# A change to a kernel

A Trainium2 kernel in Tile for eight cores. Each change is traced through the code before it is run; then its result is given, and at the end why.

## The inputs

From the reference program:

~~~python
kernel_name = 'mk_adj_resnorm_d4_adj_r2_aa1e63'
~~~

The reference program's inputs, by name, type and shape, before any split over the cores:

~~~text
x: bfloat16 [2048, 256]
adj: bfloat16 [2048, 2048]
L0_gnn_W: bfloat16 [8, 256, 32]
L0_gnn_b: bfloat16 [8, 32]
L1_gnn_W: bfloat16 [256, 1024]
L1_gnn_a: bfloat16 [4, 512, 1]
L2_gnn_W1: bfloat16 [512, 256]
L2_gnn_b1: bfloat16 [256]
L2_gnn_W2: bfloat16 [512, 256]
L2_gnn_b2: bfloat16 [256]
L3_gnn_W: bfloat16 [256, 256]
~~~

## The kernel

This version passes the check below.

~~~python
from contextlib import contextmanager
import concourse.bass as bass
from concourse import mybir
from concourse.masks import make_identity
BF = mybir.dt.bfloat16
F32 = mybir.dt.float32
ACTF = mybir.ActivationFunctionType
ALU = mybir.AluOpType
ENG = mybir.EngineType
CL = 20.0
LEAD = 2
DVE_TT = (7, 11)
WM = (16, (2, 6), (2, 6), (4, 12))
def input_shard_spec():
    return {"adj": (("core_a", "core_b", "hbm"), None)}
def kernel(tc, ins, outs):
    nc = tc.nc
    out = outs[0]
    groups = [list(range(8))]
    x, adj = ins["x"], ins["adj"]
    W0, b0 = ins["L0_gnn_W"], ins["L0_gnn_b"]
    W1, a1 = ins["L1_gnn_W"], ins["L1_gnn_a"]
    W2a, b2a, W2b, b2b = ins["L2_gnn_W1"], ins["L2_gnn_b1"], ins["L2_gnn_W2"], ins["L2_gnn_b2"]
    W3 = ins["L3_gnn_W"]
    with tc.sbuf_pool(name="sb", bufs=1) as sb, tc.sbuf_pool(name="wk", bufs=2) as wk, \
            tc.psum_pool(name="ps", bufs=1) as ps, \
            tc.manual_schedule(engines={ENG.PE, ENG.DVE, ENG.Activation, ENG.Pool}):
        def bank_a(shape, dt=F32):
            return ps.tile(shape, dt, name="pa", tag="a", bufs=4)
        def bank_t(shape, dt=BF):
            return ps.tile(shape, dt, name="pt", tag="t", bufs=2)
        def bank_y():
            return ps.tile([128, 256], F32, name="py", tag="y", bufs=2)
        a16 = sb.tile([16, 128], BF, name="a16")
        W1_sb = [sb.tile([128, 1024], BF, name=f"W1_sb{k}") for k in range(2)]
        adj_sb = [sb.tile([128, 2, 512], BF, name=f"adj_sb{g}") for g in range(4)]
        x_all = [sb.tile([128, 2, 2, 256], BF, name=f"x_all{g}") for g in range(4)]
        x_own = sb.tile([128, 2, 256], BF, name="x_own")
        W0_sb = [sb.tile([128, 8, 32], BF, name=f"W0_sb{k}") for k in range(2)]
        bias = sb.tile([128, 3, 256], BF, name="bias")
        nc.gpsimd.memset(bias[:], 0.0)
        W2a_sb = sb.tile([128, 4, 256], BF, name="W2a_sb")
        W2b_sb = sb.tile([128, 4, 256], BF, name="W2b_sb")
        W3_sb = sb.tile([128, 2, 256], BF, name="W3_sb")
        adjv = adj[:, :].rearrange("(p b) j -> p b j", b=2)
        xv = x[:, :].rearrange("(r p f) d -> p r f d", r=8, p=128)
        nc.sync.dma_start(out=a16[:], in_=a1[:, :, :].flatten().rearrange("(q d) -> q d", d=128))
        pid = nc.sync.partition_id()
        for g in range(4):
            nc.sync.dma_start(out=adj_sb[g][:], in_=adjv[:, :, g * 512:(g + 1) * 512])
        for g in range(4):
            if g == 2:
                for kc in range(2):
                    nc.sync.dma_start(out=W1_sb[kc][:], in_=W1[kc * 128:(kc + 1) * 128, :])
            if g == 3:
                for kc in range(2):
                    nc.sync.dma_start(out=W0_sb[kc][:], in_=W0[:, kc * 128:(kc + 1) * 128, :].rearrange("h k e -> k h e"))
            nc.sync.dma_start(out=x_all[g][:], in_=xv[:, 2 * g:2 * g + 2])
            if g == 0:
                for n, bsrc in enumerate((b0[:, :].flatten(), b2a[:], b2b[:])):
                    nc.sync.dma_start(out=bias[0:1, n], in_=bsrc.unsqueeze(0))
        nc.sync.dma_start(out=x_own[:], in_=x[bass.ds(pid * 256, 256), :].rearrange("(p f) d -> p f d", f=2))
        nc.scalar.preload_act_table_set("natural_log_exp_and_others")
        ident = sb.tile([128, 128], BF, name="ident")
        make_identity(nc, ident[:])
        junk = sb.tile([128, 512], BF, name="junk")
        nc.vector.memset(junk[:], 0.0)
        ones = sb.tile([128, 128], BF, name="ones")
        nc.vector.memset(ones[:], 1.0)
        eps = sb.tile([128, 1], F32, name="eps")
        nc.vector.memset(eps[:], 1e-5)
        nm256 = sb.tile([128, 128], BF, name="nm256")
        nc.vector.memset(nm256[:], -1.0 / 256)
        one1 = sb.tile([128, 1], F32, name="one1")
        nc.vector.memset(one1[:], 1.0)
        identp = sb.tile([128, 2, 256], BF, name="identp")
        nc.gpsimd.memset(identp[:], 0.0)
        for b in range(2):
            nc.gpsimd.tensor_copy(identp[:, b, b * 128:(b + 1) * 128], ident[:])
        X1 = [sb.tile([128, 142], F32, name=f"X1own{b}") for b in range(2)]
        X1b = [X1[b][:].bitcast(BF) for b in range(2)]
        x1 = [X1b[b][:, 0:256] for b in range(2)]
        E1f = [sb.tile([128, 8, 142], F32, name=f"E1_{b}") for b in range(2)]
        E1 = [E1f[b][:].bitcast(BF) for b in range(2)]
        XH = sb.tile([128, 3, 2, 131], F32, name="XH")
        XHb = XH[:].bitcast(BF)
        EH32 = [None] + [sb.tile([128, 8, 2, 131], F32, name=f"EH{h}") for h in range(1, 4)]
        EH = [None] + [EH32[h][:].bitcast(BF) for h in range(1, 4)]
        nc.gpsimd.memset(XHb[:, :, :, 256:258], 0.0)
        for b in range(2):
            nc.gpsimd.memset(X1[b][:], 0.0)
            nc.gpsimd.memset(X1b[b][:, 256:257], 4.0)
        e2_own = sb.tile([128, 2, 256], BF, name="e2_own")
        e3_own = sb.tile([128, 2, 256], BF, name="e3_own")
        e4_own = sb.tile([128, 2, 256], BF, name="e4_own")
        o_own = sb.tile([128, 2, 256], BF, name="o_own")
        E2 = [sb.tile([128, 8, 256], BF, name=f"E2_{b}") for b in range(2)]
        E3 = [sb.tile([128, 8, 256], BF, name=f"E3_{b}") for b in range(2)]
        E4 = [sb.tile([128, 8, 256], BF, name=f"E4_{b}") for b in range(2)]
        EO = [sb.tile([128, 8, 256], BF, name=f"EO_{b}") for b in range(2)]
        adjT = sb.tile([128, 16, 2, 128], BF, name="adjT")
        eaT = [[sb.tile([128, 4, 256], BF, name=f"eaT{f}_{q}") for q in range(2)] for f in range(2)]
        def warm(n, width=256, early=False):
            pt = bank_y() if early else bank_t([128, 512], F32)
            for _ in range(n):
                nc.tensor.matmul(pt[:, 0:width], lhsT=junk[:, 0:128], rhs=junk[:, 0:width], start=True, stop=True)
        def agg_mm(accs, src, n, c, extra):
            for dc in range(2):
                nc.tensor.matmul(accs[dc][:], lhsT=src[:, dc * 128:(dc + 1) * 128],
                                 rhs=adjT[:, c].rearrange("p a i -> p (a i)"),
                                 start=(n == 0 and not extra), stop=(n == 15))
        def evac_agg(accs):
            res = wk.tile([128, 2, 256], BF, name="aggT0", bufs=1)
            nc.scalar.copy(res[:, 0], accs[0][:])
            nc.vector.tensor_copy(res[:, 1], accs[1][:])
            return res
        def agg_half(accs, E, f, b, first):
            for r in range(8):
                for dc in range(2):
                    nc.tensor.matmul(accs[b][dc][:], lhsT=E[f][:, r, dc * 128:(dc + 1) * 128], rhs=adjT[:, 2 * r + f, b],
                                     start=(first and f == 0 and r == 0), stop=(f == 1 and r == 7))
        def stats(src):
            st = wk.tile([128, 6], F32, name="st", bufs=4)
            mv = wk.tile([128, 2], F32, name="mv", bufs=4)
            nc.vector.bn_stats(st[:], src)
            nc.vector.bn_aggr(mv[:], st[:])
            return mv
        def rsq(mv):
            rs = wk.tile([128, 1], F32, name="rs", bufs=4)
            nc.scalar.activation(rs[:], mv[:, 1:2], ACTF.Abs_reciprocal_sqrt, bias=eps[:])
            return rs
        def ln_apply(dst, src, mv, rs):
            nc.vector.tensor_scalar(dst, src, mv[:, 0:1], rs[:], ALU.subtract, ALU.mult)
        def transpose_own(dst, src, b):
            pt = bank_t([128, 2, 128])
            for dc in range(2):
                nc.tensor.transpose(pt[:, dc], src[:, b, dc * 128:(dc + 1) * 128], ident[:])
            nc.vector.tensor_copy(dst[:, :, b * 128:(b + 1) * 128], pt[:])
        def adj_tr(g):
            pt = bank_t([128, 4, 2, 128])
            for c in range(4):
                r, f = (4 * g + c) // 2, c % 2
                for b in range(2):
                    nc.tensor.transpose(pt[:, c, b], adj_sb[g][:, b, (r % 2) * 256 + f:(r % 2) * 256 + 256:2], ident[:])
            nc.vector.tensor_copy(adjT[:, 4 * g:4 * g + 4], pt[:])
            for f in range(2):
                nc.scalar.activation(eaT[f][g // 2][:, 2 * (g % 2):2 * (g % 2) + 2],
                                     adjT[:, 4 * g + f:4 * g + 4:2].rearrange("p r a i -> p r (a i)"), ACTF.Exp)
        accs = [bank_a([128, 256]) for _ in range(2)]
        def agg0(g):
            for c in range(4 * g, 4 * g + 4):
                agg_mm(accs, x_all[g][:, (c // 2) % 2, c % 2], c, c, False)
        warm(12, early=True)
        for g in range(4):
            adj_tr(g)
            if g < 2:
                warm(2, early=True)
        aT = sb.tile([128, 16], BF, name="aT")
        bT = sb.tile([128, 2], F32, name="bT")
        pt = bank_t([128, 16])
        nc.tensor.transpose(pt[:], a16[:], ident[0:16, 0:16])
        nc.vector.tensor_copy(aT[:], pt[:])
        agg0(0)
        pt = bank_t([128, 2, 128])
        for dc in range(2):
            nc.tensor.transpose(pt[:, dc], bias[:, 0, dc * 128:(dc + 1) * 128], ident[:])
        nc.vector.tensor_copy(bT[:], pt[:, :, 0])
        agg0(1)
        W1T = sb.tile([128, 2, 8, 128], BF, name="W1T")
        for kc in range(2):
            pt = bank_t([128, 8, 128])
            for q in range(8):
                nc.tensor.transpose(pt[:, q], W1_sb[kc][:, q * 128:(q + 1) * 128], ident[:])
            (nc.vector.tensor_copy if kc else nc.scalar.copy)(W1T[:, kc], pt[:])
        pw = bank_a([128, 2, 4, 2])
        pm = bank_t([128, 8], F32)
        Wa = sb.tile([128, 2, 8], BF, name="Wa")
        Wac = sb.tile([128, 2, 8], BF, name="Wac")
        def wa_mm():
            for kc in range(2):
                for h in range(4):
                    for dc in range(2):
                        nc.tensor.matmul(pw[:, kc, h], lhsT=W1T[:, kc, 2 * h + dc],
                                         rhs=aT[:, 4 * h + dc:4 * h + 4:2], start=(dc == 0), stop=(dc == 1))
            nc.vector.tensor_copy(Wa[:].rearrange("p c (s h) -> p c s h", s=2), pw[:].rearrange("p c h s -> p c s h"))
        W0f = [W0_sb[kc][:].rearrange("p h e -> p (h e)") for kc in range(2)]
        W0T = sb.tile([128, 2, 2, 128], BF, name="W0T")
        Wz = sb.tile([128, 2, 8], BF, name="Wz")
        xbT = sb.tile([128, 2, 256], BF, name="xbT")
        agg0(2)
        wa_mm()
        pt = bank_t([128, 2, 2, 128])
        for kc in range(2):
            for dc in range(2):
                nc.tensor.transpose(pt[:, dc, kc], W0f[kc][:, dc * 128:(dc + 1) * 128], ident[:])
        nc.scalar.copy(W0T[:], pt[:])
        for kc in range(2):
            nc.tensor.matmul(pm[:], lhsT=nm256[:], rhs=Wa[:, kc], start=(kc == 0), stop=(kc == 1))
        for kc in range(2):
            nc.vector.tensor_tensor(Wac[:, kc], Wa[:, kc], pm[:], ALU.add)
        agg0(3)
        aggT = evac_agg(accs)
        pz = bank_a([128, 2, 8])
        for kc in range(2):
            for dc in range(2):
                nc.tensor.matmul(pz[:, kc], lhsT=W0T[:, dc, kc], rhs=Wac[:, dc], start=(dc == 0), stop=(dc == 1))
        ptx = bank_t([128, 2, 2, 128])
        for dc in range(2):
            for b in range(2):
                nc.tensor.transpose(ptx[:, dc, b], x_own[:, b, dc * 128:(dc + 1) * 128], ident[:])
        nc.vector.tensor_copy(Wz[:], pz[:])
        for dc in range(2):
            nc.scalar.activation(xbT[:, dc], ptx[:, dc].rearrange("p b i -> p (b i)"), ACTF.Identity, bias=bT[:, dc:dc + 1])
        ys = [bank_y() for _ in range(2)]
        for b in range(2):
            nc.tensor.matmul(ys[b][:], lhsT=ident[:], rhs=x_own[:, b], start=True, stop=False)
            nc.tensor.matmul(ys[b][:], lhsT=ones[:], rhs=bias[:, 0], start=False, stop=False)
            for kc in range(2):
                nc.tensor.matmul(ys[b][:], lhsT=aggT[:, kc, b * 128:(b + 1) * 128], rhs=W0f[kc], start=False, stop=(kc == 1))
        psd = bank_a([128, 2, 8])
        for b in range(2):
            rows = slice(b * 128, (b + 1) * 128)
            for kc in range(2):
                nc.tensor.matmul(psd[:, b], lhsT=aggT[:, kc, rows], rhs=Wz[:, kc], start=(kc == 0), stop=False)
            for dc in range(2):
                nc.tensor.matmul(psd[:, b], lhsT=xbT[:, dc, rows], rhs=Wac[:, dc], start=False, stop=(dc == 1))
        sdc = sb.tile([128, 2, 8], F32, name="sdc")
        sdr = [X1[b][:, 130:138] for b in range(2)]
        vp = [X1[b][:, 138:142] for b in range(2)]
        shl = sb.tile([128, 2, 2, 4], BF, name="shl")
        x1T = sb.tile([128, 2, 256], BF, name="x1T")
        r_bc = sb.tile([128, 4, 256], BF, name="r_bc")
        s_bc = sb.tile([128, 4, 256], F32, name="s_bc")
        dl = sb.tile([128, 8], F32, name="dl")
        dl01 = sb.tile([128, 8], F32, name="dl01")
        nmr = sb.tile([128, 1], F32, name="nmr")
        with tc.collective(replica_groups=groups, shared_outs=[t[:] for t in (*E1f, *EH32[1:])], sems=5) as cc:
            def send(k, dst, src):
                inc = cc.remote_dma_broadcast_einops(dst, src, remote_sem=cc.sems[k], repeat="R p f -> S p R f")
                cc.wait_inc(cc.sems[k], inc, acquire=[dst])
            stt = []
            for b in range(2):
                st = wk.tile([128, 6], F32, name="st", bufs=4)
                mv = wk.tile([128, 2], F32, name="mv", bufs=4)
                nc.vector.bn_stats(st[:], ys[b][:])
                nc.vector.bn_aggr(mv[:], st[:])
                stt.append([mv, wk.tile([128, 1], F32, name="lv", bufs=4), wk.tile([128, 1], F32, name="rs", bufs=4)])
            def rstd(b):
                mv, lv, rs = stt[b]
                nc.scalar.activation(lv[:], mv[:, 1:2], ACTF.Ln, bias=eps[:])
                nc.scalar.activation(rs[:], lv[:], ACTF.Exp, scale=-0.5)
            rstd(0)
            rstd(1)
            def x1_apply(b):
                mv, lv, rs = stt[b]
                if b == 0:
                    nc.vector.tensor_scalar(x1[0], ys[0][:], mv[:, 0:1], rs[:], ALU.subtract, ALU.mult)
                else:
                    nc.scalar.activation(x1[1], ys[1][:], ACTF.Identity, bias=nmr[:], scale=rs[:])
            for b in range(2):
                mv, lv, rs = stt[b]
                nc.vector.tensor_scalar(sdr[b], psd[:, b], rs[:], None, ALU.mult)
                if b == 1:
                    nc.vector.tensor_scalar(nmr[:], mv[:, 0:1], rs[:], -1.0, ALU.mult, ALU.mult)
                nc.vector.tensor_scalar(sdc[:, b], sdr[b], CL, -CL, ALU.min, ALU.max)
                nc.scalar.activation(X1[b][:, 129:130], sdc[:, b, 4:5], ACTF.Exp)
                nc.scalar.activation(vp[b], sdc[:, b, 4:8], ACTF.Exp, scale=0.01)
                x1_apply(b)
                send(b, E1f[b][:], X1[b][:])
            nc.vector.tensor_copy(shl[:, :, 0], sdc[:, :, 0:4])
            nc.vector.tensor_tensor(shl[:, :, 1], sdc[:, :, 0:4], shl[:, :, 0], ALU.subtract)
            warm(8)
            dg = bank_t([128, 2], F32)
            for b in range(2):
                for c in range(16):
                    nc.tensor.matmul(dg[:, b:b + 1], lhsT=adjT[:, c, b], rhs=ones[:, 0:1], start=(c == 0), stop=(c == 15))
            prs = []
            def s_rows(hp):
                pr = bank_a([128, 2, 256])
                for hh in range(2):
                    for b in range(2):
                        for lo in range(2):
                            nc.tensor.matmul(pr[:, hh, b * 128:(b + 1) * 128],
                                             lhsT=shl[:, b, lo, 2 * hp + hh:2 * hp + hh + 1].to_broadcast([128, 128]),
                                             rhs=ident[:], start=(lo == 0), stop=(lo == 1))
                nc.scalar.activation(r_bc[:, 2 * hp:2 * hp + 2], pr[:], ACTF.Exp, scale=0.99)
                return pr
            def head_rows(h):
                for b in range(2):
                    ph = bank_a([128, 256])
                    for dc in range(2):
                        nc.tensor.matmul(ph[:], lhsT=x1T[:, dc, b * 128:(b + 1) * 128],
                                         rhs=W1_sb[dc][:, h * 256:(h + 1) * 256], start=(dc == 0), stop=(dc == 1))
                    nc.scalar.activation(XHb[:, h - 1, b, 0:256], ph[:], ACTF.Copy, scale=vp[b][:, h:h + 1])
                send(1 + h, EH32[h][:].rearrange("p r f c -> p r (f c)"), XH[:, h - 1].rearrange("p f c -> p (f c)"))
            pr = s_rows(0)
            for b in range(2):
                pt = bank_t([128, 2, 128])
                for dc in range(2):
                    nc.tensor.transpose(pt[:, dc], x1[b][:, dc * 128:(dc + 1) * 128], ident[:])
                nc.vector.tensor_copy(x1T[:, :, b * 128:(b + 1) * 128], pt[:])
            for b in range(2):
                nc.vector.tensor_copy(XH[:, :, b, 130:131], sdc[:, b, 5:8].unsqueeze(2))
                nc.vector.tensor_scalar(XHb[:, :, b, 256:257], vp[b][:, 1:4].unsqueeze(2), 4.0, None, ALU.mult)
                nc.scalar.activation(XH[:, :, b, 129:130], sdc[:, b, 5:8].unsqueeze(2), ACTF.Exp, scale=0.99)
            head_rows(1)
            nc.scalar.copy(s_bc[:, 0:2], pr[:])
            y1 = [bank_y() for _ in range(2)]
            y1p = sb.tile([128, 2, 256], F32, name="y1p")
            for b in range(2):
                nc.tensor.matmul(y1[b][:], lhsT=ident[:], rhs=x1[b], start=True, stop=False)
            dinv = sb.tile([128, 2], F32, name="dinv")
            Ps, pos, atts = {}, {}, {}
            def produce(t):
                h, g = t // 4, t % 4
                f, r0 = g // 2, (4 * g) % 8
                if t == 2:
                    nc.vector.tensor_scalar(dl[:], E1f[1][:, :, 134], CL, -CL, ALU.min, ALU.max)
                    nc.vector.tensor_scalar(dl01[:], dl[:], 0.01, None, ALU.mult)
                P = Ps[t] = wk.tile([128, 4, 256], BF, name="P", bufs=8)
                for k in (1, 2, 3, 0):
                    r = r0 + k
                    if k == 1 and t >= 2:
                        tmp = wk.tile([128, 256], F32, name="tmp", bufs=4)
                        if h == 0:
                            nc.scalar.activation(tmp[:], s_bc[:, h], ACTF.Relu, bias=dl[:, r:r + 1])
                            nc.scalar.activation(P[:, k], tmp[:], ACTF.Exp, scale=0.99, bias=dl01[:, r:r + 1])
                        else:
                            nc.scalar.activation(tmp[:], s_bc[:, h], ACTF.Relu, bias=EH32[h][:, r, f, 130:131])
                            nc.scalar.activation(P[:, k], tmp[:], ACTF.Exp, scale=0.99)
                    elif h == 0:
                        nc.vector.tensor_scalar(P[:, k], r_bc[:, h], E1f[f][:, r, 129:130], E1f[f][:, r, 138:139], ALU.mult, ALU.max)
                    else:
                        nc.vector.tensor_scalar(P[:, k], r_bc[:, h], EH32[h][:, r, f, 129:130], 1.0, ALU.mult, ALU.max)
                    if k == 3:
                        nc.vector.tensor_tensor(P[:, 2:4], P[:, 2:4], eaT[f][r0 // 4][:, 2:4], ALU.mult)
                eng = nc.vector if t in DVE_TT else nc.gpsimd
                eng.tensor_tensor(P[:, 0:2], P[:, 0:2], eaT[f][r0 // 4][:, 0:2], ALU.mult)
            def mm_units(units):
                for b in range(2):
                    for t, k in units:
                        att_mm(t, k, b)
            def att_mm(t, k, b):
                h, g = t // 4, t % 4
                f, r0 = g // 2, (4 * g) % 8
                if h not in pos:
                    pos[h] = [bank_a([128, 257]) for _ in range(2)]
                nc.tensor.matmul(pos[h][b][:], lhsT=Ps[t][:, k, b * 128:(b + 1) * 128],
                                 rhs=E1[f][:, r0 + k, 0:257] if h == 0 else EH[h][:, r0 + k, f, 0:257],
                                 start=(g == 0 and k == 2), stop=(g == 3 and k == 1))
            def recip(h, b):
                rz = wk.tile([128, 1], F32, name="rz", bufs=4)
                nc.vector.reciprocal(rz[:], pos[h][b][:, 256:257])
                return rz
            def epilogue(h):
                att = atts[h] = wk.tile([128, 2, 256], BF, name="att")
                for b in range(2):
                    rz = recip(h, b)
                    nc.scalar.activation(att[:, b], pos[h][b][:, 0:256], ACTF.Copy, scale=rz[:])
            def tail_tr():
                att = atts[0]
                attT = atts["T"] = wk.tile([128, 2, 2, 128], BF, name="attT", bufs=1)
                pt = bank_t([128, 2, 2, 128])
                for b in range(2):
                    for dc in range(2):
                        nc.tensor.transpose(pt[:, b, dc], att[:, b, dc * 128:(dc + 1) * 128], ident[:])
                nc.scalar.copy(attT[:], pt[:])
            def tail_mm(h):
                for b in range(2):
                    if h == 0:
                        for dc in range(2):
                            nc.tensor.matmul(y1[b][:], lhsT=atts["T"][:, b, dc], rhs=W1_sb[dc][:, 0:256], start=False, stop=False)
                    else:
                        nc.tensor.matmul(y1[b][:], lhsT=ident[:], rhs=atts[h][:, b], start=False, stop=(h == 2))
            for t in range(16 + LEAD):
                if t == 1:
                    head_rows(2)
                if t == 2:
                    pr = s_rows(1)
                    nc.scalar.copy(s_bc[:, 2:4], pr[:])
                if t == 4:
                    head_rows(3)
                if t < 16:
                    produce(t)
                if t == 5:
                    for wt, src in ((W2a_sb, W2a), (W2b_sb, W2b), (W3_sb, W3)):
                        nc.gpsimd.memset(wt[:, 0, 0:2], 0.0)
                        nc.sync.dma_start(out=wt[:], in_=src[:, :].rearrange("(c k) n -> k c n", k=128))
                    nc.scalar.activation(dinv[:], dg[:], ACTF.Ln, bias=one1[:])
                    nc.scalar.activation(dinv[:], dinv[:], ACTF.Exp, scale=-0.5)
                if t == 15:
                    nc.scalar.preload_act_table_set("abs_reciprocal_sqrt_and_small")
                c = t - LEAD
                if c >= 0:
                    if c == 15:
                        tail_mm(2)
                        mm_units([(15, 2), (15, 3), (14, 0), (14, 1), (15, 0), (15, 1)])
                    else:
                        mm_units([(c, 2), (c, 3)])
                        if c > 0:
                            mm_units([(c - 1, 0), (c - 1, 1)])
                    if c in (4, 8, 12):
                        epilogue(c // 4 - 1)
                    if c == 7:
                        tail_tr()
                    if c == 9:
                        tail_mm(0)
                    if c == 11:
                        tail_mm(1)
        y1f = sb.tile([128, 2, 256], F32, name="y1f")
        mvs, rss = [None] * 2, [None] * 2
        for b in range(2):
            nc.scalar.copy(y1p[:, b], y1[b][:])
        def last_head(b):
            rz = recip(3, b)
            nc.vector.scalar_tensor_tensor(y1f[:, b], pos[3][b][:, 0:256], rz[:], y1p[:, b], ALU.mult, ALU.add)
        def nbias(mv, rs):
            nb = wk.tile([128, 1], F32, name="nb", bufs=4)
            nc.vector.tensor_scalar(nb[:], mv[:, 0:1], rs[:], -1.0, ALU.mult, ALU.mult)
            return nb
        def own_T(dst, src, b):
            pt = bank_t([128, 2, 128])
            for dc in range(2):
                nc.tensor.transpose(pt[:, dc], src[:, b, dc * 128:(dc + 1) * 128], ident[:])
            nc.scalar.copy(dst[:, :, b * 128:(b + 1) * 128], pt[:])
        @contextmanager
        def exchange(Es, own):
            with tc.collective(replica_groups=groups, shared_outs=[o[:] for o in Es], sems=len(Es)) as cc:
                def send(b):
                    inc = cc.remote_dma_broadcast_einops(Es[b][:], own[:, b], remote_sem=cc.sems[b], repeat="R p f -> S p R f")
                    cc.wait_inc(cc.sems[b], inc, acquire=[Es[b][:]])
                yield send
        x2T = sb.tile([128, 2, 256], BF, name="x2T")
        hT = sb.tile([128, 2, 256], BF, name="hT")
        xh = sb.tile([128, 2, 256], F32, name="xh")
        y3 = sb.tile([128, 2, 256], F32, name="y3")
        x3f = sb.tile([128, 2, 256], F32, name="x3f")
        y4 = sb.tile([128, 2, 256], F32, name="y4")
        z4 = sb.tile([128, 2, 256], F32, name="z4")
        with exchange(E2, e2_own) as send:
            warm(WM[0])
            last_head(0)
            mvs[0] = stats(y1f[:, 0])
            rss[0] = rsq(mvs[0])
            last_head(1)
            ln_apply(e2_own[:, 0], y1f[:, 0], mvs[0], rss[0])
            send(0)
            mvs[1] = stats(y1f[:, 1])
            rss[1] = rsq(mvs[1])
            ln_apply(e2_own[:, 1], y1f[:, 1], mvs[1], rss[1])
            send(1)
        def conv(E, own, ownT, W, nb, warms, after):
            accs = [[bank_a([128, 128]) for _ in range(2)] for _ in range(2)]
            ys = [bank_y() for _ in range(2)]
            for b in range(2):
                own_T(ownT, own, b)
            warm(warms[0])
            for b in range(2):
                nc.tensor.matmul(ys[b][:], lhsT=ones[:], rhs=bias[:, nb], start=True, stop=False)
                for dc in range(2):
                    nc.tensor.matmul(ys[b][:], lhsT=ownT[:, dc, b * 128:(b + 1) * 128], rhs=W[:, dc], start=False, stop=False)
            warm(warms[1])
            def fin(b):
                res = wk.tile([128, 2, 128], BF, name="aggT")
                nc.scalar.copy(res[:, 0], accs[b][0][:])
                nc.vector.tensor_copy(res[:, 1], accs[b][1][:])
                for dc in range(2):
                    nc.tensor.matmul(ys[b][:], lhsT=res[:, dc], rhs=W[:, 2 + dc], start=False, stop=(dc == 1))
            for f in range(2):
                for b in range(2):
                    agg_half(accs, E, f, b, True)
                    if f == 1 and b == 1:
                        fin(0)
                        after(0, ys[0])
            fin(1)
            after(1, ys[1])
        with exchange(E3, e3_own) as send:
            def after(b, y):
                nc.vector.tensor_scalar(e3_own[:, b], y[:], 0.0, None, ALU.max)
                send(b)
            conv(E2, e2_own, x2T, W2a_sb, 1, WM[1], after)
        for b in range(2):
            nc.vector.tensor_tensor(xh[:, b], e3_own[:, b], e2_own[:, b], ALU.add)
        with exchange(E4, e4_own) as send:
            def after(b, y):
                nc.vector.scalar_tensor_tensor(y3[:, b], y[:], 0.0, xh[:, b], ALU.max, ALU.add)
                mv = mvs[b] = stats(y3[:, b])
                rs = rss[b] = rsq(mv)
                rd = wk.tile([128, 1], F32, name="rd")
                nc.vector.tensor_tensor(rd[:], rs[:], dinv[:, b:b + 1], ALU.mult)
                ln_apply(e4_own[:, b], y3[:, b], mv, rd)
                send(b)
            conv(E3, e3_own, hT, W2b_sb, 2, WM[2], after)
        for b in range(2):
            ln_apply(x3f[:, b], y3[:, b], mvs[b], rss[b])
        accs = [[bank_a([128, 128]) for _ in range(2)] for _ in range(2)]
        warm(WM[3][0])
        for b in range(2):
            for dc in range(2):
                nc.tensor.matmul(accs[b][dc][:], lhsT=e4_own[:, b, dc * 128:(dc + 1) * 128], rhs=ident[:], start=True, stop=False)
        warm(WM[3][1])
        ov = out[:, :].rearrange("(r p f) d -> p r f d", r=8, p=128)
        with exchange(EO, o_own) as send:
            def last(b):
                res = wk.tile([128, 2, 128], BF, name="aggT")
                nc.scalar.copy(res[:, 0], accs[b][0][:])
                nc.vector.tensor_copy(res[:, 1], accs[b][1][:])
                y = bank_y()
                for dc in range(2):
                    nc.tensor.matmul(y[:], lhsT=res[:, dc], rhs=W3_sb[:, dc], start=(dc == 0), stop=(dc == 1))
                nc.scalar.activation(z4[:, b], y[:], ACTF.Relu, scale=dinv[:, b:b + 1])
                nc.vector.tensor_tensor(y4[:, b], z4[:, b], x3f[:, b], ALU.add)
                mv = stats(y4[:, b])
                ln_apply(o_own[:, b], y4[:, b], mv, rsq(mv))
                send(b)
                nc.sync.dma_start(out=ov[:, :, b], in_=EO[b][:])
            for f in range(2):
                for b in range(2):
                    agg_half(accs, E4, f, b, False)
                    if f == 1 and b == 1:
                        last(0)
            last(1)
~~~

## The check

Each version is built for the chip and then run in the instruction-level simulator with its race detector on. The run must end, and the outputs must be finite and agree with the reference within bounds. A version can fail by a data race, a semaphore race, a deadlock, NaN or inf, wrong values, a read of memory that it has not written, or a refusal by the build. The simulator fills memory that was never written with NaN and refuses most reads of bytes that still belong to an earlier tile. Tile gives a tile its slot at its first write; tiles of one tag take their slots in the order in which the code first writes them, while other ready work may be reordered; a deadlock over slots is found when the kernel is built. The race detector takes semaphore waits and drains, with what follows from them, as order. Queue order serves between TensorE's matmuls and transposes, except in the row-tile case below; on another engine it does not order a compute instruction's write after an earlier compute instruction's read, whatever the distance. It also counts as data races, when nothing orders them, two engines on one PSUM bank and 32-partition quadrant, reads included; two matmuls from different row tiles of one tiling mode into one bank and quadrant; and two Pool instructions in which different Q7 cores both read or both write the same 16 partitions, the cores being counted from each operand's start partition. A wait on an engine's compute instruction covers its earlier compute instructions. Most reads of SBUF or PSUM bytes last written under another tensor's name are refused, padding included.

## Change 1, to the kernel above

~~~diff
--- before.py
+++ after.py
@@ -9,8 +9,8 @@
 ENG = mybir.EngineType
 CL = 20.0
 LEAD = 2
-DVE_TT = (7, 11)
-WM = (16, (2, 6), (2, 6), (4, 12))
+DVE_TT = (15,)
+WM = (15, 5, 14, 14)
 def input_shard_spec():
     return {"adj": (("core_a", "core_b", "hbm"), None)}
 def kernel(tc, ins, outs):
@@ -114,8 +114,8 @@
             nc.scalar.copy(res[:, 0], accs[0][:])
             nc.vector.tensor_copy(res[:, 1], accs[1][:])
             return res
-        def agg_half(accs, E, f, b, first):
-            for r in range(8):
+        def agg_half(accs, E, f, b, first, rows=range(8)):
+            for r in rows:
                 for dc in range(2):
                     nc.tensor.matmul(accs[b][dc][:], lhsT=E[f][:, r, dc * 128:(dc + 1) * 128], rhs=adjT[:, 2 * r + f, b],
                                      start=(first and f == 0 and r == 0), stop=(f == 1 and r == 7))
@@ -125,9 +125,9 @@
             nc.vector.bn_stats(st[:], src)
             nc.vector.bn_aggr(mv[:], st[:])
             return mv
-        def rsq(mv):
+        def rsq(mv, scale=1.0, bias=None):
             rs = wk.tile([128, 1], F32, name="rs", bufs=4)
-            nc.scalar.activation(rs[:], mv[:, 1:2], ACTF.Abs_reciprocal_sqrt, bias=eps[:])
+            nc.scalar.activation(rs[:], mv[:, 1:2], ACTF.Abs_reciprocal_sqrt, scale=scale, bias=eps[:] if bias is None else bias)
             return rs
         def ln_apply(dst, src, mv, rs):
             nc.vector.tensor_scalar(dst, src, mv[:, 0:1], rs[:], ALU.subtract, ALU.mult)
@@ -231,8 +231,8 @@
         x1T = sb.tile([128, 2, 256], BF, name="x1T")
         r_bc = sb.tile([128, 4, 256], BF, name="r_bc")
         s_bc = sb.tile([128, 4, 256], F32, name="s_bc")
-        dl = sb.tile([128, 8], F32, name="dl")
-        dl01 = sb.tile([128, 8], F32, name="dl01")
+        dl = sb.tile([128, 2, 8], F32, name="dl")
+        dl01 = sb.tile([128, 2, 8], F32, name="dl01")
         nmr = sb.tile([128, 1], F32, name="nmr")
         with tc.collective(replica_groups=groups, shared_outs=[t[:] for t in (*E1f, *EH32[1:])], sems=5) as cc:
             def send(k, dst, src):
@@ -269,12 +269,7 @@
                 send(b, E1f[b][:], X1[b][:])
             nc.vector.tensor_copy(shl[:, :, 0], sdc[:, :, 0:4])
             nc.vector.tensor_tensor(shl[:, :, 1], sdc[:, :, 0:4], shl[:, :, 0], ALU.subtract)
-            warm(8)
-            dg = bank_t([128, 2], F32)
-            for b in range(2):
-                for c in range(16):
-                    nc.tensor.matmul(dg[:, b:b + 1], lhsT=adjT[:, c, b], rhs=ones[:, 0:1], start=(c == 0), stop=(c == 15))
-            prs = []
+            warm(16)
             def s_rows(hp):
                 pr = bank_a([128, 2, 256])
                 for hh in range(2):
@@ -309,22 +304,20 @@
             y1p = sb.tile([128, 2, 256], F32, name="y1p")
             for b in range(2):
                 nc.tensor.matmul(y1[b][:], lhsT=ident[:], rhs=x1[b], start=True, stop=False)
-            dinv = sb.tile([128, 2], F32, name="dinv")
             Ps, pos, atts = {}, {}, {}
             def produce(t):
                 h, g = t // 4, t % 4
                 f, r0 = g // 2, (4 * g) % 8
-                if t == 2:
-                    nc.vector.tensor_scalar(dl[:], E1f[1][:, :, 134], CL, -CL, ALU.min, ALU.max)
-                    nc.vector.tensor_scalar(dl01[:], dl[:], 0.01, None, ALU.mult)
+                if t in (0, 2):
+                    nc.vector.tensor_scalar(dl[:, f], E1f[f][:, :, 134], CL, -CL, ALU.min, ALU.max)
                 P = Ps[t] = wk.tile([128, 4, 256], BF, name="P", bufs=8)
                 for k in (1, 2, 3, 0):
                     r = r0 + k
-                    if k == 1 and t >= 2:
+                    if k == 1:
                         tmp = wk.tile([128, 256], F32, name="tmp", bufs=4)
                         if h == 0:
-                            nc.scalar.activation(tmp[:], s_bc[:, h], ACTF.Relu, bias=dl[:, r:r + 1])
-                            nc.scalar.activation(P[:, k], tmp[:], ACTF.Exp, scale=0.99, bias=dl01[:, r:r + 1])
+                            nc.scalar.activation(tmp[:], s_bc[:, h], ACTF.Relu, bias=dl[:, f, r:r + 1])
+                            nc.scalar.activation(P[:, k], tmp[:], ACTF.Exp, scale=0.99, bias=dl01[:, f, r:r + 1])
                         else:
                             nc.scalar.activation(tmp[:], s_bc[:, h], ACTF.Relu, bias=EH32[h][:, r, f, 130:131])
                             nc.scalar.activation(P[:, k], tmp[:], ACTF.Exp, scale=0.99)
@@ -332,6 +325,8 @@
                         nc.vector.tensor_scalar(P[:, k], r_bc[:, h], E1f[f][:, r, 129:130], E1f[f][:, r, 138:139], ALU.mult, ALU.max)
                     else:
                         nc.vector.tensor_scalar(P[:, k], r_bc[:, h], EH32[h][:, r, f, 129:130], 1.0, ALU.mult, ALU.max)
+                    if k == 2 and t in (0, 2):
+                        nc.vector.tensor_scalar(dl01[:, f], dl[:, f], 0.01, None, ALU.mult)
                     if k == 3:
                         nc.vector.tensor_tensor(P[:, 2:4], P[:, 2:4], eaT[f][r0 // 4][:, 2:4], ALU.mult)
                 eng = nc.vector if t in DVE_TT else nc.gpsimd
@@ -373,12 +368,12 @@
                     else:
                         nc.tensor.matmul(y1[b][:], lhsT=ident[:], rhs=atts[h][:, b], start=False, stop=(h == 2))
             for t in range(16 + LEAD):
-                if t == 1:
+                if t == 2:
                     head_rows(2)
-                if t == 2:
+                if t == 4:
                     pr = s_rows(1)
                     nc.scalar.copy(s_bc[:, 2:4], pr[:])
-                if t == 4:
+                if t == 6:
                     head_rows(3)
                 if t < 16:
                     produce(t)
@@ -386,8 +381,6 @@
                     for wt, src in ((W2a_sb, W2a), (W2b_sb, W2b), (W3_sb, W3)):
                         nc.gpsimd.memset(wt[:, 0, 0:2], 0.0)
                         nc.sync.dma_start(out=wt[:], in_=src[:, :].rearrange("(c k) n -> k c n", k=128))
-                    nc.scalar.activation(dinv[:], dg[:], ACTF.Ln, bias=one1[:])
-                    nc.scalar.activation(dinv[:], dinv[:], ACTF.Exp, scale=-0.5)
                 if t == 15:
                     nc.scalar.preload_act_table_set("abs_reciprocal_sqrt_and_small")
                 c = t - LEAD
@@ -399,7 +392,7 @@
                         mm_units([(c, 2), (c, 3)])
                         if c > 0:
                             mm_units([(c - 1, 0), (c - 1, 1)])
-                    if c in (4, 8, 12):
+                    if c in (4, 8, 13):
                         epilogue(c // 4 - 1)
                     if c == 7:
                         tail_tr()
@@ -434,49 +427,62 @@
         hT = sb.tile([128, 2, 256], BF, name="hT")
         xh = sb.tile([128, 2, 256], F32, name="xh")
         y3 = sb.tile([128, 2, 256], F32, name="y3")
-        x3f = sb.tile([128, 2, 256], F32, name="x3f")
+        x3s = sb.tile([128, 2, 256], F32, name="x3s")
         y4 = sb.tile([128, 2, 256], F32, name="y4")
-        z4 = sb.tile([128, 2, 256], F32, name="z4")
         with exchange(E2, e2_own) as send:
             warm(WM[0])
+            dg = bank_t([128, 2], F32)
+            for b in range(2):
+                for c in range(16):
+                    nc.tensor.matmul(dg[:, b:b + 1], lhsT=adjT[:, c, b], rhs=ones[:, 0:1], start=(c == 0), stop=(c == 15))
             last_head(0)
             mvs[0] = stats(y1f[:, 0])
             rss[0] = rsq(mvs[0])
-            last_head(1)
             ln_apply(e2_own[:, 0], y1f[:, 0], mvs[0], rss[0])
             send(0)
+            last_head(1)
             mvs[1] = stats(y1f[:, 1])
             rss[1] = rsq(mvs[1])
             ln_apply(e2_own[:, 1], y1f[:, 1], mvs[1], rss[1])
             send(1)
+        deg1 = sb.tile([128, 2], F32, name="deg1")
+        epsd = sb.tile([128, 2], F32, name="epsd")
+        sqd = sb.tile([128, 2], F32, name="sqd")
+        nc.vector.tensor_scalar(deg1[:], dg[:], 1.0, None, ALU.add)
+        nc.vector.tensor_scalar(epsd[:], deg1[:], 1e-5, None, ALU.mult)
+        nc.scalar.activation(sqd[:], deg1[:], ACTF.Abs_reciprocal_sqrt)
+        nc.vector.tensor_tensor(sqd[:], sqd[:], deg1[:], ALU.mult)
         def conv(E, own, ownT, W, nb, warms, after):
             accs = [[bank_a([128, 128]) for _ in range(2)] for _ in range(2)]
             ys = [bank_y() for _ in range(2)]
             for b in range(2):
                 own_T(ownT, own, b)
-            warm(warms[0])
-            for b in range(2):
-                nc.tensor.matmul(ys[b][:], lhsT=ones[:], rhs=bias[:, nb], start=True, stop=False)
-                for dc in range(2):
-                    nc.tensor.matmul(ys[b][:], lhsT=ownT[:, dc, b * 128:(b + 1) * 128], rhs=W[:, dc], start=False, stop=False)
-            warm(warms[1])
+            warm(warms)
             def fin(b):
                 res = wk.tile([128, 2, 128], BF, name="aggT")
                 nc.scalar.copy(res[:, 0], accs[b][0][:])
                 nc.vector.tensor_copy(res[:, 1], accs[b][1][:])
                 for dc in range(2):
                     nc.tensor.matmul(ys[b][:], lhsT=res[:, dc], rhs=W[:, 2 + dc], start=False, stop=(dc == 1))
-            for f in range(2):
-                for b in range(2):
-                    agg_half(accs, E, f, b, True)
-                    if f == 1 and b == 1:
-                        fin(0)
-                        after(0, ys[0])
+            agg_half(accs, E, 0, 0, True)
+            for b in range(2):
+                nc.tensor.matmul(ys[b][:], lhsT=ones[:], rhs=bias[:, nb], start=True, stop=False)
+                for dc in range(2):
+                    nc.tensor.matmul(ys[b][:], lhsT=ownT[:, dc, b * 128:(b + 1) * 128], rhs=W[:, dc], start=False, stop=False)
+            agg_half(accs, E, 0, 1, True)
+            agg_half(accs, E, 1, 0, True)
+            agg_half(accs, E, 1, 1, True, range(4))
+            fin(0)
+            after(0, ys[0])
+            agg_half(accs, E, 1, 1, True, range(4, 8))
             fin(1)
             after(1, ys[1])
         with exchange(E3, e3_own) as send:
             def after(b, y):
-                nc.vector.tensor_scalar(e3_own[:, b], y[:], 0.0, None, ALU.max)
+                if b == 0:
+                    nc.scalar.activation(e3_own[:, b], y[:], ACTF.Relu)
+                else:
+                    nc.vector.tensor_scalar(e3_own[:, b], y[:], 0.0, None, ALU.max)
                 send(b)
             conv(E2, e2_own, x2T, W2a_sb, 1, WM[1], after)
         for b in range(2):
@@ -485,20 +491,18 @@
             def after(b, y):
                 nc.vector.scalar_tensor_tensor(y3[:, b], y[:], 0.0, xh[:, b], ALU.max, ALU.add)
                 mv = mvs[b] = stats(y3[:, b])
-                rs = rss[b] = rsq(mv)
-                rd = wk.tile([128, 1], F32, name="rd")
-                nc.vector.tensor_tensor(rd[:], rs[:], dinv[:, b:b + 1], ALU.mult)
-                ln_apply(e4_own[:, b], y3[:, b], mv, rd)
+                ln_apply(e4_own[:, b], y3[:, b], mv, rsq(mv, scale=deg1[:, b:b + 1], bias=epsd[:, b:b + 1]))
                 send(b)
             conv(E3, e3_own, hT, W2b_sb, 2, WM[2], after)
         for b in range(2):
-            ln_apply(x3f[:, b], y3[:, b], mvs[b], rss[b])
+            rx = wk.tile([128, 1], F32, name="rx")
+            nc.vector.tensor_tensor(rx[:], rsq(mvs[b])[:], sqd[:, b:b + 1], ALU.mult)
+            ln_apply(x3s[:, b], y3[:, b], mvs[b], rx)
         accs = [[bank_a([128, 128]) for _ in range(2)] for _ in range(2)]
-        warm(WM[3][0])
         for b in range(2):
             for dc in range(2):
                 nc.tensor.matmul(accs[b][dc][:], lhsT=e4_own[:, b, dc * 128:(dc + 1) * 128], rhs=ident[:], start=True, stop=False)
-        warm(WM[3][1])
+        warm(WM[3])
         ov = out[:, :].rearrange("(r p f) d -> p r f d", r=8, p=128)
         with exchange(EO, o_own) as send:
             def last(b):
@@ -508,15 +512,15 @@
                 y = bank_y()
                 for dc in range(2):
                     nc.tensor.matmul(y[:], lhsT=res[:, dc], rhs=W3_sb[:, dc], start=(dc == 0), stop=(dc == 1))
-                nc.scalar.activation(z4[:, b], y[:], ACTF.Relu, scale=dinv[:, b:b + 1])
-                nc.vector.tensor_tensor(y4[:, b], z4[:, b], x3f[:, b], ALU.add)
+                nc.vector.scalar_tensor_tensor(y4[:, b], y[:], 0.0, x3s[:, b], ALU.max, ALU.add)
                 mv = stats(y4[:, b])
-                ln_apply(o_own[:, b], y4[:, b], mv, rsq(mv))
+                ln_apply(o_own[:, b], y4[:, b], mv, rsq(mv, bias=epsd[:, b:b + 1]))
                 send(b)
                 nc.sync.dma_start(out=ov[:, :, b], in_=EO[b][:])
-            for f in range(2):
-                for b in range(2):
-                    agg_half(accs, E4, f, b, False)
-                    if f == 1 and b == 1:
-                        last(0)
+            agg_half(accs, E4, 0, 0, False)
+            agg_half(accs, E4, 0, 1, False)
+            agg_half(accs, E4, 1, 0, False)
+            agg_half(accs, E4, 1, 1, False, range(4))
+            last(0)
+            agg_half(accs, E4, 1, 1, False, range(4, 8))
             last(1)
~~~

### Trace

1. Hunks in order.
- Constants: `DVE_TT = (15,)`; `WM` becomes four plain integers.
- `agg_half` gains `rows`; `rsq` gains `scale` and `bias`.
- `dl` and `dl01` become `[128, 2, 8]`, one row of 8 per `f`.
- `warm(16)` replaces `warm(8)`. The `dg` matmuls leave this place (tag "t"), and `prs` goes.
- `dinv` goes. `produce` writes `dl[:, f]` at t 0 and 2, takes the ScalarE path for k == 1 at every t, and writes `dl01[:, f]` inside the k loop.
- `head_rows(2)` moves from t 1 to 2, `s_rows(1)` from 2 to 4, `head_rows(3)` from 4 to 6 (tag "a"). The `dinv` activations go, and the third `epilogue` moves from c 12 to 13.
- `x3s` replaces `x3f`; `z4` goes. `dg` is now built in the E2 exchange; `deg1`, `epsd`, `sqd` are new.
- `conv` and the last layer split the final half-aggregation into rows 0-3 and 4-7. E3's `after(0)` goes to ScalarE, and the normalisations use `deg1`, `epsd` and `sqd`.

2. Constants and helpers. `warm(WM[0])` gives 15, `warm(warms)` receives 5 and then 14, and `warm(WM[3])` gives 14. Every use that indexed a tuple was rewritten with it. `rsq` computes Abs_reciprocal_sqrt(scale·var + bias), and the default bias is still `eps[:]`, memset early.

3. `produce(0)` by hand: h = 0, g = 0, f = 0, r0 = 0. `t in (0, 2)` holds, so VectorE writes `dl[:, 0]` from `E1f[0][:, :, 134]`. That column is 130 + 4, the clamped score's source in `X1`, so the data is right and `cc.wait_inc(... acquire=[dst])` covers its arrival. The first k of `(1, 2, 3, 0)` is 1, with r = 1:
 - `nc.scalar.activation(tmp[:], s_bc[:, h], ACTF.Relu, bias=dl[:, f, r:r + 1])` reads `dl[:, 0, 1]`, just written, and `s_bc[:, 0]`, written by `nc.scalar.copy(s_bc[:, 0:2], pr[:])` before the loop.
 - `nc.scalar.activation(P[:, k], tmp[:], ACTF.Exp, scale=0.99, bias=dl01[:, f, r:r + 1])` reads `dl01[:, 0, 1]`.

4. Who writes `dl01[:, 0, 1]` before that read? The tile is declared by `dl01 = sb.tile([128, 2, 8], F32, name="dl01")` with no memset. Its only writer in the whole kernel is `nc.vector.tensor_scalar(dl01[:, f], dl[:, f], 0.01, None, ALU.mult)`, under `if k == 2 and t in (0, 2)`. In the order 1, 2, 3, 0 that line runs in the second trip, after the k = 1 trip has already issued its read. Nothing earlier than t = 0 writes the tile.

5. Could the dependency tracking turn it round? The accesses are recorded in the order traced: the read comes first and the write second, so the pair is at most a write after a read. The VectorE write would be made to follow the ScalarE read, not precede it. ScalarE and VectorE are also under `tc.manual_schedule`, with the code's order. The read therefore meets memory without a writer, and with "a tile gets its slot at its first write" the tile has no slot of its own yet at this read.

6. Other trips. t = 1: f = 0, r0 = 4, r = 5; `dl01[:, 0, 5]` was written at t = 0, k = 2, which is sound. t = 2: f = 1, r0 = 0, r = 1; `dl01[:, 1, 1]` is read at k = 1 while row 1 is written only at k = 2, so the same fault occurs a second time. t = 3: r = 5, row 1 is written by then. From t = 4 the h > 0 branch does not use `dl01`. In the old text the write of `dl01` stood before the loop and the ScalarE branch began at t = 2, so that read had its writer.

7. Tag "a", four banks. Could the moved calls wait for ever? t = 2: `head_rows(2)` takes two banks, released by its Copy activations, then `pos[0]` takes two. t = 4: `pr` takes one with `pos[0]` holding two. `nc.scalar.copy(s_bc[:, 2:4], pr[:])` releases it. t = 6: `head_rows(3)` takes the two free banks, then `pos[1]` takes them at c = 4 before `epilogue(0)`. Slots come from a free pool, and by these counts live banks never exceed four. At c = 12 `pos[3]` takes the banks of `pos[1]`, freed by `epilogue(1)` at c = 8, while `pos[2]` waits for c = 13. No cycle appears.

8. Data timing of the moves: `s_bc[:, 2]` and `r_bc[:, 2]` are first used at t = 8, written at t = 4. `EH32[2]` is used at t = 8 and sent at t = 2; `EH32[3]` is used at t = 12 and sent at t = 6. `epilogue(2)` at c = 13 precedes `tail_mm(2)` at c = 15.

9. `dg` sits in a "t" bank, read by the `deg1` line; the other "t" bank serves meanwhile, and VectorE reaches `deg1` without needing a later transpose. The algebra: rsqrt(deg1·var + deg1·1e-5) equals the old rs·dinv. At the end, relu(y) + sqrt(deg1)·x3 normalised with eps·deg1 equals the old result, since relu commutes with a positive scale.

10. The split `agg_half` keeps `start` at f = 0, r = 0 and `stop` at f = 1, r = 7. `fin(0)` reads `accs[0]`, finished by `agg_half(accs, E, 1, 0, True)`, and each accumulator has its own bank. The paused `accs[1]` group is not touched by ScalarE or VectorE. The Relu into `e3_own[:, 0]` is a legal ScalarE write to SBUF.

11. Weighing. The read of `dl01[:, 0, 1]` in `produce(0)` before its only writer is certain on every schedule, and it comes before all the later hunks. If its bytes were passed on, NaN as the Exp bias would follow, but the unwritten read itself is met first. The other hunks showed no fault. The forecast is a refused read of memory that was never written.

Verdict before the run: it reads memory that it has not written, or goes out of bounds (chance of passing: 3 in 100).

### Result

The version read memory that it had not written, or went out of bounds.

~~~text
concourse.bass_interp.WorkerFailure: Worker process crashed during simulation: 1 (exit code 1), 2 (exit code 1), 3 (exit code 1), 4 (exit code 1), 5 (exit code 1), 6 (exit code 1), 7 (exit code 1), 8 (exit code 1)
Worker 1 raised RuntimeError: Attempt to read data for sbuf tensor dl01_399 (id: 71) accessed memory that's uninitialized
(The other workers' errors are in this exception's `raised`, and on stderr.)
~~~

## Trying a fix

Step 4 found this fault, and step 6 its repeat: all eight workers refuse the read of `dl01_399`, the k = 1 bias. The repair must supply each `f` row before either read, so the write belongs directly after `dl[:, f]`, before the loop, for both t = 0 and 2.

~~~diff
--- before.py
+++ after.py
@@ -311,4 +311,5 @@
                 if t in (0, 2):
                     nc.vector.tensor_scalar(dl[:, f], E1f[f][:, :, 134], CL, -CL, ALU.min, ALU.max)
+                    nc.vector.tensor_scalar(dl01[:, f], dl[:, f], 0.01, None, ALU.mult)
                 P = Ps[t] = wk.tile([128, 4, 256], BF, name="P", bufs=8)
                 for k in (1, 2, 3, 0):
@@ -326,6 +327,4 @@
                     else:
                         nc.vector.tensor_scalar(P[:, k], r_bc[:, h], EH32[h][:, r, f, 129:130], 1.0, ALU.mult, ALU.max)
-                    if k == 2 and t in (0, 2):
-                        nc.vector.tensor_scalar(dl01[:, f], dl[:, f], 0.01, None, ALU.mult)
                     if k == 3:
                         nc.vector.tensor_tensor(P[:, 2:4], P[:, 2:4], eaT[f][r0 // 4][:, 2:4], ALU.mult)
~~~

Both rows of `dl01` now have their writer before the first ScalarE Exp that reads them, and the tile stays allocated with one slot, so no space is added. The write depends only on `dl[:, f]`, so no cycle arises. What remains is a fault hidden behind the crash: the moved `head_rows` calls, the late `dg` bank, or the rescaled normalisation. Counting slots and redoing the algebra shows none, so a pass is likely. Chance of passing: 90 in 100.

The patched version passed the check.

The run confirms that both rows of `dl01` are written before their first reads; the other hunks passed only together, and the patched version was not run on a chip. The patch cures the fault. It gives up only the late place of the `dl01` write, behind VectorE's k = 2 product. Between Relu and Exp would also do. "all eight workers refuse the read": eight exited, but only worker 1's error is printed.

## Why change 1 failed

The deciding rule, that never-written memory may as a rule not be read, is the check's. In the kernel before the change, the `dl01` write stood before the k loop at t = 2, and `if k == 1 and t >= 2` kept ScalarE off the tile until then. A chip would be harmed too: by the code, the bias would be whatever bytes lay there, corrupting the head-0 weights of r = 1 for both `f`.

The trace in hindsight. The forecast before the first run was right. Steps 4 and 6 decided it and hold. The pass of the patched version settles, for the simulator and these inputs, the doubts of steps 7 to 10 on the "a" banks, the moved sends, the `deg1` algebra and the split aggregation, taken together. Step 5's remark that the tile "has no slot of its own yet" rests on the stated slot rule; the message speaks only of uninitialized memory.

To carry over. When a change moves a write into a loop that walks an explicit order such as `(1, 2, 3, 0)`, or lets a read start at an earlier trip, list the trips in that order and find the write that precedes the first read of each slice.
